# A change to a kernel

A Trainium2 kernel in raw Bass. Each change is traced through the code before it is run; then its result is given, and at the end why.

## The inputs

From the reference program:

~~~python
kernel_name = 'mk_conv_attn_hybrid_d2_conv_nhwc512_r4_eaf68a'
~~~

The reference program's inputs, by name, type and shape:

~~~text
x: float32 [16, 16, 16, 128]
L0_conv_w_qkv: float32 [1536, 128]
L0_conv_pos_embedding: float32 [15, 15]
L0_conv_w_out: float32 [128, 512]
L0_conv_b_out: float32 [128]
L1_attn_w_qkv: float32 [128, 384]
L1_attn_b_qkv: float32 [384]
L1_attn_w_out: float32 [128, 128]
L1_attn_b_out: float32 [128]
L1_ffn_router_w: float32 [8, 128]
L1_ffn_router_b: float32 [8]
L1_ffn_fc1_w: float32 [8, 512, 128]
L1_ffn_fc1_b: float32 [8, 512]
L1_ffn_fc2_w: float32 [8, 128, 256]
L1_ffn_fc2_b: float32 [8, 128]
~~~

## The kernel

This version passes the check below. Parts that the changes do not touch are left out, as marked.

~~~python
import numpy as np
import concourse.bass as bass
from concourse import mybir
from contextlib import ExitStack
B, C = 16, 128
TOK = 256
NTOK = B * TOK
H0, D0 = 16, 32
NCH = H0 * D0 // 128
WIN = 64
NWIN = TOK // WIN
H1, D1 = 8, 16
PAD1 = 32
QK1 = 2 * C
PIECES = 3
HROWS = PIECES * D1
MROW = 2 * HROWS
NPAIR = H1 // 2
W1COLS = 3 * C
E, HID, TOPK = 8, 256, 2
NFC = E * HID // 128
TS = 256
NS = TS // 128
REGION = NTOK
NULL_ROW = E * REGION
NT = (TOPK * NTOK - E) // TS + E
ROW = C + 2
WT = 4 * 128 + 2 * C + 5
STG = 4
XB = 6
YB = 3
GRP = 512
NGRP = NTOK // GRP
MAXT = NTOK // TS
AU, BU = 4, 8
GU = 10
QUAD = 4
ST_LAG = 5
PTBUFS = 8
TB = 4
RBUFS = 4
GATHER_AWAKE = 32
SCALE0 = D0 ** -0.5
SCALE1 = C ** -0.5
EPS = 1e-5
C0_DMAS, C1_DMAS, F_DMAS = (2 + NCH) * 16, 13 * 16, 16
GN_FIRST = B // 4
class Image:
    def __init__(self, j, half, par):
        self.j, self.half, self.par = j, half, par
    def cols(self, width):
        return slice(self.j * width, (self.j + 1) * width)
def wait(eng, sem, value):
    if value <= 0:
        return
    eng.wait_ge(sem, value)
def chunk_use(n):
    return n + n // NCH
def value_use(pr):
    return (NCH + 1) * pr + NCH
def turned_head(J, prev, n):
    k = n - ST_LAG
    if k >= 0:
        return [] if J is None else [(J, k)]
    return [] if prev is None else [(prev, k + BU)]
def maxima(J, prev, n):
    if n == QUAD:
        return [] if J is None else [(J, 0)]
    return [(prev, 1)] if n == 0 and prev is not None else []
def four_heads(J, n):
    return [(J, {3: 0, 5: QUAD}[n])] if J is not None and n in (3, 5) else []
def turned(J, prev, n):
    if n % 2:
        return []
    u = n // 2 - 1
    return [(x, u % AU) for x in ((J if u >= 0 else prev),) if x is not None]
def applied(J, prev, n):
    return turned(J, prev, n - 1) if n % 2 else []
def collected(J, prev, n):
    if n % 2:
        return []
    return applied(J, prev, n - 1) if n else ([] if prev is None else [(prev, 2)])
def values_made(G, A, n):
    if n % NCH:
        return []
    return [(x, (n // NCH - 1) % 2) for x in ((G if n else A),) if x is not None]
def hybrid_kernel(nc, x_tok, x_ch, w0, wo0, bo0, pos, mask, ident_d, gmat_d, sel_d, iota_d,
                  w1, bq1, bk1, bv1, wo1, bo1, rw, rb, f1, f1b, f2, f2b, out):
    f32, f32r, bf16, u32 = mybir.dt.float32, mybir.dt.float32r, mybir.dt.bfloat16, mybir.dt.uint32
    ALU, ACT, AX = mybir.AluOpType, mybir.ActivationFunctionType, mybir.AxisListType
    ctx = ExitStack()
    with ctx:
        def sb(name, shape, dt=f32):
            return ctx.enter_context(nc.sbuf_tensor(name, shape, dt))
        def sem(name):
            return ctx.enter_context(nc.semaphore(name))
        def sem2(name):
            return [sem(f"{name}{p}") for p in range(2)]
# ... lines 99 to 151 left out
        with ExitStack() as first:
            def sf(name, shape):
                return first.enter_context(nc.sbuf_tensor(name, shape, f32))
# ... lines 155 to 162 left out
        def sa_(name, shape, dt=f32):
            return attention.enter_context(nc.sbuf_tensor(name, shape, dt))
# ... lines 165 to 189 left out
        v1 = sa_("v1", [128, 2, 2, H1, PAD1])
        pa = sa_("pa", [128, AU, 8, WIN])
        mxa = sa_("mxa", [128, 2, 8])
        sma = sa_("sma", [128, 2, 8])
        rca = sa_("rca", [128, 2, 8])
# ... lines 195 to 228 left out
        slots = nc.dram_tensor("slots", (NULL_ROW + TS, ROW), f32).ap()
        ysl = nc.dram_tensor("ysl", (TOPK * NTOK + NT * TS, C), f32).ap()
        def bank(name):
            return ctx.enter_context(nc.psum_tensor(name, [128, 512], f32))
# ... lines 233 to 247 left out
        g_mm, g_ev = sem("g_mm"), sem("g_ev")
        sa_mm, sa_add, sa_max, sa_sub, sa_exp, sa_sum, sa_rcp, sa_nrm = (
            sem(n) for n in ("sa_mm", "sa_add", "sa_max", "sa_sub", "sa_exp", "sa_sum", "sa_rcp", "sa_nrm"))
        ta_mm, ta_ev, oa_mm, oa_ev = (sem(n) for n in ("ta_mm", "ta_ev", "oa_mm", "oa_ev"))
        sb_mm, sb_max, mt_mm, mt_ev, st_mm, st_exp = (
# ... lines 253 to 288 left out
        LAGS = (2, 1, 0, -1, -2, -3, -4, -5, -6)
        def peeled(i):
            return [Image(i + lag, (i + lag) // 2, (i + lag) % 2) if 0 <= i + lag < B else None for lag in LAGS]
        def pipeline(iteration, after=None):
            for i in range(-2, B + 6):
                iteration(*peeled(i))
                if after is not None:
                    after(i)
        def rows_landed(eng):
            for b in range(YB):
                eng.wait_ge(y_dma[b], 16 * NS * ((NT - 1 - b) // YB + 1))
        def projection(J, use):
            return pM if J.j < 2 and use % 2 else pG
        def projection_read(J, use):
            return J.j * GU + use - (1 if J.j < 2 else 0)
        GN_PARTS = (range(0, GN_FIRST), range(GN_FIRST, B))
# ... lines 305 to 370 left out
            def after(i):
                if i == B:
                    sp.wait_ge(sa_mm, B * AU)
                    sp.wait_ge(oa_mm, B * AU)
                    sp.dma_start(fw[:, :, 0:4 * 128], f1.rearrange("p (e k) -> p e k", e=E)).then_inc(d_fw, 16)
                    sp.dma_start(fw[:, :, 4 * 128:4 * 128 + 2 * C], f2.rearrange("p (e k) -> p e k", e=E)).then_inc(d_fw, 16)
                    sp.dma_start(fw[:, :, WT - 5:WT - 1], f1b.rearrange("p (e k) -> p e k", e=E)).then_inc(d_fw, 16)
                    sp.dma_start(fw[:, :, WT - 1], f2b.rearrange("e c -> c e"), allow_slow_non_contiguous=True)\
                      .then_inc(d_fw, 16)
# ... lines 380 to 401 left out
        def _(pool):
# ... lines 403 to 407 left out
            def group_roots(part):
                t = slice(GN_PARTS[part].start, GN_PARTS[part].stop)
                pool.wait_ge(gn_eps, part + 1)
                pool.tensor_tensor(grs[:, t], gsq[:, t], half[:, t], ALU.pow).then_inc(gn_pow, 1)
                pool.wait_ge(gn_pow, part + 1)
            group_roots(0)
            def image(j):
                return Image(j, j // 2, j % 2)
# ... lines 416 to 428 left out
            def depart(K, n):
                for J, (s, k) in departures(K, n):
                    if (s, k) == (0, 0):
                        scatter_ready(J)
                    scatter(J, s, k)
            def scatter_ready(J):
                pool.wait_ge(r_two, J.j + 1)
                pool.wait_ge(z_slot[J.par], J.half * 16 + 16)
                pool.wait_ge(q_w2, J.j + 1)
                pool.wait_ge(q_slot, J.j + 1)
            def scatter(J, s, k):
                pool.indirect_dma_start(
                    slots, bass.IndirectOffsetOnAxis(ap=slot[:, J.j % RBUFS, k, s:s + 1], axis=0),
                    rec[:, J.j % RBUFS, s, k, :], None).then_inc(slot_dma[J.j % RBUFS], 16)
            def iteration(X, G, A, M, Bm, T, R, L, K):
# ... lines 444 to 474 left out
                for n in range(8):
# ... lines 476 to 503 left out
                    if A is not None and n % 2 == 0:
                        u = n // 2
                        pool.wait_ge(sa_max, A.j * AU + (u + 1))
                        pool.tensor_tensor(pa[:, u, :, :], pa[:, u, :, :],
                                           mxa[:, u % 2, :].unsqueeze(2).to_broadcast([128, 8, WIN]),
                                           ALU.subtract).then_inc(sa_sub, 1)
                    if A is not None and n % 2 == 1:
                        u = n // 2
                        b = u % 2
                        pool.wait_ge(sa_rcp, A.j * AU + (u + 1))
                        pool.tensor_tensor(pa[:, u, :, :], pa[:, u, :, :],
                                           rca[:, b, :].unsqueeze(2).to_broadcast([128, 8, WIN]),
                                           ALU.mult).then_inc(sa_nrm, 1)
# ... lines 517 to 550 left out
        def _(a):
# ... lines 552 to 558 left out
            def iteration(X, G, A, M, Bm, T, R, L, K):
                def keys_or_queries(n):
                    a.wait_ge(g_mm, G.j * GU + (chunk_use(n) + 1))
                    if n < NCH:
                        wait(a, sa_mm, (G.j - 1) * AU)
                        a.activation(k0[:, G.par, n, :], projection(G, chunk_use(n))[:, 0:TOK], ACT.Copy).then_inc(g_ev, 1)
                    else:
                        wait(a, sa_mm, (G.j - 1) * AU)
                        if G.j < 2:
                            a.wait_ge(c_dve, (WVL, W1L)[G.j])
                        a.activation(q0[:, G.par, n - NCH, :], projection(G, chunk_use(n))[:, 0:TOK], ACT.Copy,
                                     scale=SCALE0).then_inc(g_ev, 1)
                for n in range(8):
# ... lines 572 to 621 left out
                    if A is not None and n % 2 == 1:
                        u = n // 2
                        a.wait_ge(sa_sub, A.j * AU + (u + 1))
                        a.activation(pa[:, u, :, :], pa[:, u, :, :], ACT.Exp).then_inc(sa_exp, 1)
                    if G is not None and n % 2 == 1:
                        keys_or_queries(n)
# ... lines 628 to 647 left out
                    for J, u in turned(A, M, n):
                        wait(a, ta_mm, J.j * AU + (u + 1))
                        wait(a, oa_mm, J.j * AU + (u - 1))
                        a.activation(pta[:, u % 2, :], pTA[:, :], ACT.Copy).then_inc(ta_ev, 1)
                    for J, q in maxima(Bm, T, n):
                        a.wait_ge(mt_mm, J.j * 2 + q + 1)
                        a.activation(q1[MROW:MROW + QUAD, J.par, 2 * q:2 * q + 2, :],
                                     pTB[MROW:MROW + QUAD, 0:TOK].unsqueeze(1).to_broadcast([QUAD, 2, TOK]),
                                     ACT.Copy).then_inc(mt_ev, 1)
            def after(i):
                if i == -1:
                    a.wait_ge(d_c1, C1_DMAS)
                    a.activation(w1s[:, 0:C], w1s[:, 0:C], ACT.Copy, scale=SCALE1).then_inc(c_act, 1)
                    a.wait_ge(c_act, W1S)
                    a.activation(w1h[:, :], w1s, ACT.Copy).then_inc(c_act, 1)
                    a.activation(bq1x[:, :], bq1s[:, :], ACT.Copy, scale=SCALE1).then_inc(c_act, 1)
            pipeline(iteration, after)
            a.wait_ge(ob_mm, B * BU)
            a.wait_ge(r_f, B)
            a.wait_ge(m_v, B)
            a.wait_ge(d_fw, 64)
            a.wait_ge(t_dexp, 1)
            def weights(t):
                if t >= STG:
                    a.wait_ge(y_ev, t - STG + 1)
                e = a.value_load(t_exp[0:1, t:t + 1], min_val=0, max_val=E - 1)
                a.activation(ws[:, t % STG, :], fw[:, bass.ds(e, 1), :].rearrange("p a k -> p (a k)"), ACT.Copy)\
                 .then_inc(e_w, 1)
            def gate(t):
                a.wait_ge(e_w, t + 1)
                a.wait_ge(e_h1, t + 1)
                wait(a, e_gat, t - 1)
                for c in range(2):
                    last = a.activation(sil[:, t % 2, c, :], (pSA, pSB)[t % 2][:, c * TS:(c + 1) * TS], ACT.Silu,
                                        bias=ws[:, t % STG, WT - 5 + c:WT - 4 + c])
                last.then_inc(e_sil, 1)
            def evict(t):
                a.wait_ge(e_y, t + 1)
                wait(a, y_T, t - 1)
                a.activation(yt[:, t % 2, :], (pOB, pOA)[t % 2][:, 0:TS], ACT.Identity,
                             bias=ws[:, t % STG, WT - 1:WT]).then_inc(y_ev, 1)
            weights(0)
            weights(1)
            for t in range(NT + 1):
                if t < NT:
                    gate(t)
                if t > 0:
                    evict(t - 1)
                if t + 2 < NT:
                    weights(t + 2)
            rows_landed(a)
            for g in range(NGRP):
                a.dma_start(yc[:, 1, g, :].rearrange("p (s c) -> p s c", c=C), ysl_v[1, g]).then_inc(y_in[g // 2], 16)
        @block.vector
        def _(v):
            def statistics(images, part):
                for j in images:
                    if j % 4 == 0:
                        v.wait_ge(d_x[j // 4], 16)
                    last = v.bn_stats(gst[:, j, :], xch[:, j * TOK:(j + 1) * TOK])
                last.then_inc(gn_own, 1)
                v.wait_ge(gn_own, 5 * part - 4)
                for j in images:
                    last = v.bn_aggr(gmv[:, j, :], gst[:, j, :])
                last.then_inc(gn_own, 1)
                v.wait_ge(gn_own, 5 * part - 3)
                t = slice(images.start, images.stop)
                v.tensor_tensor(gsq[:, t], gmv[:, t, 0], gmv[:, t, 0], ALU.mult).then_inc(gn_own, 1)
                v.wait_ge(gn_own, 5 * part - 2)
                v.tensor_tensor(gmv[:, t, 1], gmv[:, t, 1], gsq[:, t], ALU.add).then_inc(gn_e2, 1)
            def group_variance(images, part):
                t = slice(images.start, images.stop)
                v.wait_ge(gn_mm, part)
                v.tensor_copy(gsum[:, t, :], pOB[:, 2 * t.start:2 * t.stop].rearrange("p (b t) -> p b t", t=2))\
                 .then_inc(gn_cp, 1)
                v.wait_ge(gn_cp, part)
                v.tensor_tensor(gsq[:, t], gsum[:, t, 0], gsum[:, t, 0], ALU.mult).then_inc(gn_own, 1)
                v.wait_ge(gn_own, 5 * part - 1)
                v.tensor_tensor(gsq[:, t], gsum[:, t, 1], gsq[:, t], ALU.subtract).then_inc(gn_own, 1)
                v.wait_ge(gn_own, 5 * part)
                v.tensor_scalar(gsq[:, t], gsq[:, t], EPS, None, ALU.add).then_inc(gn_eps, 1)
            statistics(GN_PARTS[0], 1)
            group_variance(GN_PARTS[0], 1)
            v.wait_ge(c_act, W0H)
            v.tensor_tensor(w0l[:, :], w0s, w0h[:, :].bitcast(f32), ALU.subtract).then_inc(c_dve, 1)
            v.wait_ge(c_act, WVH)
            v.tensor_tensor(wvl[:, :], wvs, wvh[:, :].bitcast(f32), ALU.subtract).then_inc(c_dve, 1)
            v.wait_ge(d_mask, 16)
            v.wait_ge(d_pos, 16 * 16)
            for pr in range(2):
                for ky in range(8):
                    last = v.tensor_tensor(bias0[:, pr, :, ky], posr[:, :, 7 - ky], masks[:, pr, :, ky], ALU.add)
            last.then_inc(c_dve, 1)
            statistics(GN_PARTS[1], 2)
            v.wait_ge(z_pool, 3)
            v.tensor_scalar(later[:, :], laterf[:, :], 0.0, None, ALU.is_gt).then_inc(z_later, 1)
            def iteration(X, G, A, M, Bm, T, R, L, K):
                for n in range(8):
                    if L is not None and n == 2:
                        if L.j == 0:
                            v.wait_ge(d_f, F_DMAS)
                            v.wait_ge(z_pool, 5)
                        v.wait_ge(r_lg, L.j + 1)
                        if K is not None:
                            v.wait_ge(q_pos, K.j + 1)
                        v.tensor_tensor(lg[:, :, :], pTA[:, 0:2 * E].rearrange("p (s e) -> p s e", s=2), rbs[:, :, :],
                                        ALU.add).then_inc(r_lgev, 1)
                    if L is not None and n == 4:
                        v.wait_ge(q_top, L.j * 3 + 1)
                        wait(v, q_exp, L.j)
                        v.tensor_tensor(rdel[:, :, :], mx8[:, :, 1:2], mx8[:, :, 0:1], ALU.subtract).then_inc(q_d, 1)
                        for s in range(2):
                            last = v.max_index(ix8[:, s, :], mx8[:, s, :], lg[:, s, :])
                        last.then_inc(q_top, 1)
                    if K is not None and n == 0:
                        v.wait_ge(q_both, K.j + 1)
                        wait(v, q_pos, K.j)
                        v.tensor_tensor(ahead[:, 0, :], ahead[:, 1, :], both[:, 1 - K.par, 1, :], ALU.add).then_inc(q_fin, 1)
                        v.wait_ge(q_fin, K.j * 3 + 1)
                        v.tensor_tensor(ahead[:, 1, :], ahead[:, 0, :], both[:, K.par, 0, :], ALU.add).then_inc(q_a1, 1)
                    if K is not None and n == 1:
                        v.wait_ge(q_den, K.j + 1)
                        v.wait_ge(r_two, K.j + 1)
                        v.reciprocal(rec[:, K.j % RBUFS, :, 0, C:C + 1], rden[:, :, :]).then_inc(q_fin, 1)
                    if K is not None and n == 2:
                        v.wait_ge(q_pos, K.j + 1)
                        wait(v, q_mine, K.j)
                        v.tensor_tensor(place[:, :, :], pTA[:, 2 * E:4 * E].rearrange("p (s e) -> p s e", s=2),
                                        ebase[:, :].unsqueeze(1).to_broadcast([128, 2, E]), ALU.add).then_inc(q_place, 1)
                    if L is not None and n == 3:
                        v.wait_ge(r_lgev, L.j + 1)
                    if L is not None and n == 3:
                        for s in range(2):
                            last = v.max(mx8[:, s, :], lg[:, s, :])
                        last.then_inc(q_top, 1)
                    if K is not None and n == 4:
                        v.wait_ge(q_mine, K.j + 1)
                        v.tensor_reduce(slotf[:, :, :], mine[:, :, :, :], AX.X, ALU.add).then_inc(q_fin, 1)
                    if K is not None and n == 5:
                        v.wait_ge(q_fin, K.j * 3 + 3)
                        wait(v, slot_dma[K.j % RBUFS], K.j // RBUFS * 64)
                        v.tensor_copy(slot[:, K.j % RBUFS, :, :], slotf[:, :, :]).then_inc(q_slot, 1)
                    if M is not None and n == 3:
                        v.wait_ge(m_o, M.j + 1)
                        v.wait_ge(m_xb, M.j + 1)
                        wait(v, m_tb, M.j)
                        v.tensor_tensor(t1[:, :, :], pM[:, 0:TOK].rearrange("p (s c) -> p s c", s=2),
                                        xt[:, M.par, :, :], ALU.add).then_inc(m_t, 1)
                        v.wait_ge(m_t, M.j + 1)
                        for s in range(2):
                            last = v.bn_stats(st1[:, s, :], t1[:, s, :])
                        last.then_inc(m_st, 1)
                    if R is not None and n == 2:
                        v.wait_ge(r_o, R.j + 1)
                        v.wait_ge(m_tb, R.j + 1)
                        wait(v, res_dma, R.j * 16)
                        v.tensor_tensor(t2[:, :, :], pOB[:, 0:TOK].rearrange("p (s c) -> p s c", s=2),
                                        t1b[:, R.j % TB, :, :], ALU.add).then_inc(r_t, 1)
                    if K is not None and n == 2:
                        v.wait_ge(q_fin, K.j * 3 + 2)
                        v.tensor_tensor(rec[:, K.j % RBUFS, :, 1, C:C + 1], rec[:, K.j % RBUFS, :, 0, C:C + 1], rexp[:, :, :],
                                        ALU.mult).then_inc(q_w2, 1)
                    if T is not None and n == 7:
                        heads = pOB[:, :].rearrange("p (s h e) -> p s h e", s=2, e=PAD1)
                        v.wait_ge(ot_mm, T.j + 1)
                        v.reciprocal(rco[:, :, :], heads[:, :, :, D1]).then_inc(ot_rcp, 1)
                        wait(v, on_mm, T.j)
                        v.wait_ge(ot_rcp, T.j + 1)
                        v.tensor_tensor(on1[:, :, :, :], heads[:, :, :, 0:D1],
                                        rco[:, :, :].unsqueeze(3).to_broadcast([128, 2, H1, D1]), ALU.mult).then_inc(ot_nrm, 1)
                    if M is not None and n == 3:
                        v.wait_ge(m_st, M.j + 1)
                    if Bm is not None:
                        bank = (pSB, pSA)[n % 2]
                        v.wait_ge(sb_mm, Bm.j * BU + (n + 1))
                        r = MROW + n // 2 % 2 * 2
                        if Bm.j == 0:
                            v.wait_ge(z_pool, 8)
                        v.tensor_reduce(mxb[:, Bm.par, n // QUAD, n % 2, r:r + 2],
                                        bank[:, :].rearrange("p (a k) -> p a k", a=2), AX.X,
                                        ALU.max, negate=True).then_inc(sb_max, 1)
                    if M is not None and n == 6:
                        v.wait_ge(m_qhi, M.j + 1)
                        v.scalar_tensor_tensor(kst1[:, 1, :], pM[:, 0:TOK], bk1s[:, 0:1], kst1[:, 0, :].bitcast(f32),
                                               ALU.add, ALU.subtract).then_inc(m_klo, 1)
                        v.scalar_tensor_tensor(qst1[:, 2, :], pM[:, TOK:2 * TOK], bq1x[:, 0:1], qst1[:, 0, :].bitcast(f32),
                                               ALU.add, ALU.subtract).then_inc(m_qlo, 1)
                    if M is not None and n == 3:
                        for s in range(2):
                            last = v.bn_aggr(mv1[:, s, :], st1[:, s, :])
                        last.then_inc(m_ag, 1)
                        v.wait_ge(m_ag, M.j + 1)
                        v.tensor_scalar(rs1[:, :], mv1[:, :, 1], EPS, None, ALU.add).then_inc(m_eps, 1)
                    if R is not None and n == 4:
                        wait(v, r_two, R.j - 1)
                        v.wait_ge(r_pow, R.j + 1)
                        for s in range(2):
                            last = v.tensor_scalar(tn2[:, R.par, s, :], t2[:, s, :],
                                                   mv2[:, s, 0:1], rs2[:, s:s + 1], ALU.subtract, ALU.mult)
                        last.then_inc(r_tn, 1)
                    if A is not None and n % 4 == 0:
                        if A.j == 0 and n == 0:
                            v.wait_ge(c_dve, BIAS)
                        for u, bank in ((n // 2, pSA), (n // 2 + 1, pOA)):
                            v.wait_ge(sa_mm, A.j * AU + (u + 1))
                            wait(v, ta_mm, (A.j - 1) * AU + (u + 1))
                            v.tensor_tensor(pa[:, u, :, :].rearrange("p (r c) k -> p r c k", r=2),
                                            bank[:, :].rearrange("p (r c k) -> p r c k", r=2, c=NCH),
                                            bias0[:, :, :, :].rearrange("p r x y -> p r (x y)").unsqueeze(2)
                                            .to_broadcast([128, 2, NCH, WIN]), ALU.add).then_inc(sa_add, 1)
                    if A is not None and n % 4 == 0:
                        u = n // 2
                        b = u % 2
                        v.wait_ge(sa_add, A.j * AU + (u + 1))
                        wait(v, sa_sub, A.j * AU + (u - 1))
                        v.tensor_reduce(mxa[:, b, :], pa[:, u, :, :], AX.X, ALU.max).then_inc(sa_max, 1)
                    if M is not None and n == 5:
                        v.wait_ge(m_hi, M.j + 1)
                        v.tensor_tensor(t1l[:, :], pM[:, 0:TOK], t1h[:, :].bitcast(f32),
                                        ALU.subtract).then_inc(m_lo, 1)
                    if A is not None and n % 2 == 1:
                        u = n // 2
                        b = u % 2
                        v.wait_ge(sa_exp, A.j * AU + (u + 1))
                        v.tensor_reduce(sma[:, b, :], pa[:, u, :, :], AX.X, ALU.add).then_inc(sa_sum, 1)
                    if R is not None and n == 2:
                        v.wait_ge(r_t, R.j + 1)
                        for s in range(2):
                            last = v.bn_stats(st2[:, s, :], t2[:, s, :])
                        last.then_inc(r_st, 1)
                        v.wait_ge(r_st, R.j + 1)
                    if A is not None and n % 2 == 1:
                        v.wait_ge(sa_sum, A.j * AU + (u + 1))
                        wait(v, sa_nrm, A.j * AU + (u - 1))
                        v.reciprocal(rca[:, b, :], sma[:, b, :]).then_inc(sa_rcp, 1)
                    if A is not None and n % 4 == 1:
                        u = n // 2 + 1
                        b = u % 2
                        v.wait_ge(sa_add, A.j * AU + (u + 1))
                        wait(v, sa_sub, A.j * AU + (u - 1))
                        v.tensor_reduce(mxa[:, b, :], pa[:, u, :, :], AX.X, ALU.max).then_inc(sa_max, 1)
                    if R is not None and n == 2:
                        for s in range(2):
                            last = v.bn_aggr(mv2[:, s, :], st2[:, s, :])
                        last.then_inc(r_ag, 1)
                    if R is not None and n == 2:
                        v.wait_ge(r_ag, R.j + 1)
                        v.tensor_scalar(rs2[:, :], mv2[:, :, 1], EPS, None, ALU.add).then_inc(r_eps, 1)
                    if M is not None and n == 3:
                        wait(v, m_T, M.j)
                        v.wait_ge(m_pow, M.j + 1)
                        for s in range(2):
                            last = v.tensor_scalar(tn1[:, s, :], t1[:, s, :],
                                                   mv1[:, s, 0:1], rs1[:, s:s + 1], ALU.subtract, ALU.mult)
                        last.then_inc(m_tn, 1)
                    if L is not None and n == 5:
                        v.wait_ge(q_top, L.j * 3 + 2)
                        if K is not None:
                            v.wait_ge(q_mine, K.j + 1)
                        v.tensor_tensor(chose[:, :, :, :], iota[:, :].unsqueeze(1).unsqueeze(1).to_broadcast([128, 2, 2, E]),
                                        ix8[:, :, 0:2].rearrange("p s k -> p k s").unsqueeze(3).to_broadcast([128, 2, 2, E]),
                                        ALU.is_equal).then_inc(q_top, 1)
                    if L is not None and n == 7:
                        v.wait_ge(q_exp, L.j + 1)
                        v.tensor_scalar(rden[:, :, :], rexp[:, :, :], 1.0, None, ALU.add).then_inc(q_den, 1)
            def after(i):
                if i == -1:
                    v.wait_ge(c_act, W1H)
                    v.tensor_tensor(w1l[:, :], w1s, w1h[:, :].bitcast(f32), ALU.subtract).then_inc(c_dve, 1)
                    group_variance(GN_PARTS[1], 2)
            pipeline(iteration, after)
            v.wait_ge(ob_mm, B * BU)
            v.wait_ge(q_a1, B)
            v.tensor_tensor(total[:, :], ahead[:, 1, :], both[:, (B - 1) % 2, 1, :], ALU.add).then_inc(t_tot, 1)
            v.wait_ge(z_pool, 6)
            v.tensor_scalar(upto[:, :, :], upto[:, :, :], 0.0, None, ALU.is_ge).then_inc(t_chain, 1)
            v.wait_ge(t_mm, 1)
            v.tensor_copy(cnt[:, :], pM[:, 0:E]).then_inc(t_cnt, 1)
            v.wait_ge(t_cnt, 1)
            v.tensor_tensor(over[:, :, :], cnt[:, :].unsqueeze(2).to_broadcast([128, E, MAXT]),
                            step_n[:, :].unsqueeze(1).to_broadcast([128, E, MAXT]), ALU.is_gt).then_inc(t_chain, 1)
            v.wait_ge(t_chain, 2)
            v.tensor_reduce(tiles_e[:, :], over[:, :, :], AX.X, ALU.add).then_inc(t_chain, 1)
            v.wait_ge(t_chain, 3)
            v.tensor_tensor(sums_e[:, :, :], tiles_e[:, :].unsqueeze(1).to_broadcast([128, E, E]), upto[:, :, :],
                            ALU.mult).then_inc(t_chain, 1)
            v.wait_ge(t_chain, 4)
            v.tensor_reduce(ends_e[:, :], sums_e[:, :, :], AX.X, ALU.add).then_inc(t_chain, 1)
            v.wait_ge(t_chain, 5)
            v.tensor_tensor(past[:, :, :], tile_n[:, :].unsqueeze(2).to_broadcast([128, NT, E]),
                            ends_e[:, :].unsqueeze(1).to_broadcast([128, NT, E]), ALU.is_ge).then_inc(t_chain, 1)
            v.wait_ge(t_chain, 6)
            v.tensor_reduce(of_e[:, :], past[:, :, :], AX.X, ALU.add).then_inc(t_chain, 1)
            v.tensor_tensor(pastn[:, :, :], past[:, :, :], tiles_e[:, :].unsqueeze(1).to_broadcast([128, NT, E]),
                            ALU.mult).then_inc(t_chain, 1)
            v.wait_ge(t_chain, 7)
            v.tensor_scalar(t_exp[:, :], of_e[:, :], float(E - 1), None, ALU.min).then_inc(t_dexp, 1)
            v.wait_ge(t_chain, 8)
            v.tensor_reduce(begun[:, :], pastn[:, :, :], AX.X, ALU.add).then_inc(t_chain, 1)
            v.wait_ge(t_chain, 9)
            v.tensor_tensor(within[:, :], tile_n[:, :], begun[:, :], ALU.subtract).then_inc(t_chain, 1)
            v.wait_ge(t_chain, 10)
            v.tensor_scalar(within[:, :], within[:, :], float(TS), None, ALU.mult).then_inc(t_chain, 1)
            v.wait_ge(t_chain, 11)
            v.scalar_tensor_tensor(first_row[:, :], of_e[:, :], float(REGION), within[:, :], ALU.mult, ALU.add)\
             .then_inc(t_chain, 1)
            v.wait_ge(t_chain, 12)
            v.tensor_scalar(t_row[:, :], first_row[:, :], float(NULL_ROW), None, ALU.min).then_inc(t_drow, 1)
            def use_of_tiles():
                v.tensor_tensor(own[:, :, :], iota[:, :].unsqueeze(1).to_broadcast([128, NT, E]),
                                of_e[:, :].unsqueeze(2).to_broadcast([128, NT, E]), ALU.is_equal).then_inc(t_chain, 1)
                v.wait_ge(t_chain, 13)
                v.tensor_tensor(ownn[:, :, :], own[:, :, :], cnt[:, :].unsqueeze(1).to_broadcast([128, NT, E]),
                                ALU.mult).then_inc(t_chain, 1)
                v.wait_ge(t_chain, 14)
                v.tensor_reduce(left[:, :], ownn[:, :, :], AX.X, ALU.add).then_inc(t_chain, 1)
                v.wait_ge(t_chain, 15)
                v.tensor_tensor(left[:, :], left[:, :], within[:, :], ALU.subtract).then_inc(t_chain, 1)
                v.wait_ge(t_chain, 16)
                v.tensor_tensor(valid[:, :, :], left[:, :].unsqueeze(2).to_broadcast([128, NT, NS]),
                                row_n[:, :].unsqueeze(1).to_broadcast([128, NT, NS]), ALU.is_gt).then_inc(t_chain, 1)
                v.wait_ge(t_chain, 17)
                v.tensor_tensor(unused[:, :, :], valid[:, :, :], spare[:, :, :],
                                ALU.mult).then_inc(t_chain, 1)
                v.wait_ge(t_chain, 18)
                v.tensor_tensor(unused[:, :, :], spare[:, :, :], unused[:, :, :],
                                ALU.subtract).then_inc(t_valid, 1)
            def tokens(t):
                v.wait_ge(e_xT, t + 1)
                wait(v, e_h2, t - 1)
                v.tensor_copy(xs[:, t % 2, :], pG[:, 0:TS]).then_inc(e_x, 1)
            def gated(t):
                v.wait_ge(e_h2, t + 1)
                v.wait_ge(e_sil, t + 1)
                wait(v, e_y, t - 1)
                for c in range(2):
                    last = v.scalar_tensor_tensor(act[:, t % 2, c, :], (pTA, pTB)[t % 2][:, c * TS:(c + 1) * TS],
                                                  ws[:, t % STG, WT - 3 + c:WT - 2 + c], sil[:, t % 2, c, :],
                                                  ALU.add, ALU.mult)
                last.then_inc(e_gat, 1)
            def rows_out(t):
                v.wait_ge(x_dma[t % XB], 16 * (t // XB + 1))
                wait(v, y_dma[t % YB], 16 * NS * (t // YB))
                wait(v, e_dst, 2 * t)
                v.tensor_tensor(dsf[:, :], xt2[:, t % XB, :, C + 1].bitcast(u32), valid[:, t, :], ALU.mult)\
                 .then_inc(e_dst, 1)
                v.wait_ge(e_dst, 2 * t + 1)
                v.tensor_tensor(dst[:, t % YB, :], dsf[:, :], unused[:, t, :], ALU.add).then_inc(e_dst, 1)
            def weighted(t):
                v.wait_ge(y_T, t + 1)
                v.tensor_tensor(yo[:, t % YB, :, :], pM[:, 0:TS].rearrange("p (s c) -> p s c", s=NS),
                                xt2[:, t % XB, :, C:C + 1].to_broadcast([128, NS, C]), ALU.mult).then_inc(y_w, 1)
            v.wait_ge(t_dexp, 1)
            tokens(0)
            use_of_tiles()
            v.wait_ge(t_valid, 1)
            for t in range(NT + 2):
                if t + 1 < NT:
                    tokens(t + 1)
                if 0 <= t - 2:
                    rows_out(t - 2)
                if t < NT:
                    gated(t)
                if 0 <= t - 2:
                    weighted(t - 2)
            for g in range(NGRP):
                if g == 0:
                    v.wait_ge(res_dma, 16 * B)
                v.wait_ge(y_in[g // 2], 64)
                v.tensor_tensor(yc[:, 0, g, :], yc[:, 0, g, :], res2[:, g * GRP:(g + 1) * GRP], ALU.add).then_inc(o_one, 1)
                if g % 2 == 1:
                    v.wait_ge(o_one, g + 1)
                    v.tensor_tensor(yc[:, 0, g, :], yc[:, 0, g, :], yc[:, 1, g, :], ALU.add).then_inc(o_odd, 1)
        @block.tensor
        def _(pe):
            def split_product(out_, wh, wl, xh, xl):
                pe.matmul(out_, wh, xh, start=True, stop=False)
                pe.matmul(out_, wl, xh, start=False, stop=False)
                return pe.matmul(out_, wh, xl, start=False, stop=True)
            def keep_awake(bank, count):
                for _ in range(count):
                    pe.matmul(bank[:, :], w0h[:, 0:128], w0h[:, 0:512], start=True, stop=True)
            def group_means(part):
                images = GN_PARTS[part]
                pe.wait_ge(gn_e2, part + 1)
                pe.matmul(pOB[:, 2 * images.start:2 * images.stop], gmat,
                          gmv[:, images.start:images.stop, :].rearrange("p b t -> p (b t)"),
                          start=True, stop=True).then_inc(gn_mm, 1)
            pe.wait_ge(d_gm, 16)
            group_means(0)
            def iteration(X, G, A, M, Bm, T, R, L, K):
                def keys_or_queries(n):
                    if n == 0:
                        if G.j == 0:
                            pe.wait_ge(c_act, W0H)
                            keep_awake(pSB, 6)
                        pe.wait_ge(x_l, G.j + 1)
                        if G.j == 0:
                            pe.wait_ge(c_dve, W0L)
                        if G.j == 1:
                            pe.wait_ge(gn_cp, 1)
                            group_means(1)
                    wait(pe, g_ev, projection_read(G, chunk_use(n)))
                    c = NCH + n if n < NCH else n - NCH
                    split_product(projection(G, chunk_use(n))[:, 0:TOK], w0h[:, c * 128:(c + 1) * 128], w0l[:, c * 128:(c + 1) * 128],
                                  xnh[:, G.par, :], xnl[:, G.par, :]).then_inc(g_mm, 1)
                for n in range(8):
                    if A is not None and M is not None and Bm is None:
                        keep_awake(pSB, 1)
                    if G is None and Bm is not None and M is not None:
                        if n > 0 or A is None:
                            pe.wait_ge(g_ev, B * GU)
                            keep_awake(pG, 2)
                    elif A is None and R is not None and (T is not None or n in (3, 5)):
                        keep_awake(pG, 4)
                    if Bm is not None:
                        if n % 2 == 0:
                            pe.wait_ge(kq_dma[Bm.par][n // 2], Bm.half * 48 + 48)
                        wait(pe, sb_max, Bm.j * BU + (n - 1))
                        if A is not None and n % 2 == 1:
                            pe.wait_ge(sa_add, A.j * AU + (n // 2 + 1))
                        if R is not None and n == 6:
                            pe.wait_ge(r_f, R.j + 1)
                        pe.matmul((pSB, pSA)[n % 2][:, :], q1[0:MROW, Bm.par, n // 2, n % 2 * 128:(n % 2 + 1) * 128],
                                  kbd1[Bm.par][0:MROW, n // 2, :, :].rearrange("p a k -> p (a k)"), start=True, stop=True)\
                          .then_inc(sb_mm, 1)
                    if R is not None and n == 5:
                        pe.wait_ge(r_tn, R.j + 1)
                        if Bm is not None:
                            pe.wait_ge(sb_max, Bm.j * BU + n)
                        for s in range(2):
                            mm = pe.transpose(pSB[:, s * 128:(s + 1) * 128], tn2[:, R.par, s, :], ident[:, :])
                        mm.then_inc(r_T, 1)
                    if A is not None and n % 4 == 0:
                        u = n // 2
                        if u == 0:
                            pe.wait_ge(g_ev, A.j * GU + (chunk_use(2 * NCH - 1) + 1))
                        wait(pe, sa_add, A.j * AU + u)
                        wait(pe, oa_ev, A.j * AU - 1 if u == 0 else A.j * AU + 1)
                        if Bm is not None:
                            wait(pe, sb_max, Bm.j * BU + n)
# ... lines 1089 to 1133 left out
                    for J, u in applied(A, M, n):
# ... lines 1135 to 1138 left out
                        if A is not None and n % 4 == 1:
                            pe.wait_ge(sa_add, A.j * AU + n // 2 + 2)
                        for w in range(NWIN):
                            for jj in range(2):
# ... lines 1143 to 1162 left out
                    for J, u in turned(A, M, n):
# ... lines 1164 to 1171 left out
                        for jj in range(4):
                            mm = pe.transpose(pTA[:, jj * 128:(jj + 1) * 128],
                                              pa[:, u, 2 * jj:2 * jj + 2, :].rearrange("p h k -> p (h k)"),
                                              ident[:, :])
                        mm.then_inc(ta_mm, 1)
# ... lines 1177 to 1242 left out
            def turn_tokens(t):
                pe.wait_ge(x_dma[t % XB], 16 * (t // XB + 1))
                wait(pe, e_x, t)
                for n in range(NS):
                    mm = pe.transpose(pG[:, n * 128:(n + 1) * 128], xt2[:, t % XB, n, 0:C], ident[:, :])
                mm.then_inc(e_xT, 1)
            def hidden(t, first_piece, bank, done):
                for c in range(2):
                    w = slice((first_piece + c) * 128, (first_piece + c + 1) * 128)
                    mm = pe.matmul(bank[:, c * TS:(c + 1) * TS], ws[:, t % STG, w], xs[:, t % 2, :],
                                   start=True, stop=True)
                mm.then_inc(done, 1)
            def projected(t):
                y = (pOB, pOA)[t % 2]
                pe.wait_ge(e_gat, t + 1)
                wait(pe, y_ev, t - 1)
                for c in range(2):
                    w = slice(4 * 128 + c * C, 4 * 128 + (c + 1) * C)
                    mm = pe.matmul(y[:, 0:TS], ws[:, t % STG, w], act[:, t % 2, c, :], start=(c == 0), stop=(c == 1))
                mm.then_inc(e_y, 1)
            def turn_rows(t):
                pe.wait_ge(y_ev, t + 1)
                if t == 0:
                    pe.wait_ge(t_cnt, 1)
                wait(pe, y_w, t)
                for n in range(NS):
                    mm = pe.transpose(pM[:, n * 128:(n + 1) * 128], yt[:, t % 2, n * 128:(n + 1) * 128], ident[:, :])
                mm.then_inc(y_T, 1)
# ... lines 1271 to 1287 left out
def kernel(x, L0_conv_w_qkv, L0_conv_pos_embedding, L0_conv_w_out, L0_conv_b_out, L1_attn_w_qkv, L1_attn_b_qkv,
# ... lines 1289 to 1292 left out
    def host(a):
        return np.asarray(a)
# ... lines 1295 to 1308 left out
    iota = np.tile(np.arange(E, dtype=np.float32), (128, 1))
    def padded(a):
        a = a.reshape((H1, D1) + a.shape[1:])
        return np.concatenate([a, np.zeros_like(a)], axis=1).reshape((H1 * PAD1,) + a.shape[2:])
    w1 = host(L1_attn_w_qkv)
    bq = host(L1_attn_b_qkv)
    def twice(a):
        a = a.reshape(a.shape[:-1] + (2, 1, 64))
        return np.concatenate([a, a], axis=-2).reshape(a.shape[:-3] + (QK1,))
# ... lines 1318 to 1344 left out
    args = [nc.dram_tensor(n, a.shape, mybir.dt.from_np(a.dtype), kind="ExternalInput").ap()
            for n, a in arrays.items()]
    out = nc.dram_tensor("out_dram", (NTOK, C), mybir.dt.float32, kind="ExternalOutput").ap()
# ... lines 1348 to 1352 left out
~~~

## The check

Each version is built for the chip and then run in the instruction-level simulator with its race detector on. The run must end, and the outputs must be finite and agree with the reference within bounds. A version can fail by a data race, a semaphore race, a deadlock, NaN or inf, wrong values, a read of memory that it has not written, or a refusal by the build. The simulator fills memory that was never written with NaN and refuses most reads of bytes that still belong to an earlier tile.

## Change 1, to the kernel above

~~~diff
--- before.py
+++ after.py
@@ -855,7 +855,7 @@
                                             bank[:, :].rearrange("p (r c k) -> p r c k", r=2, c=NCH),
                                             bias0[:, :, :, :].rearrange("p r x y -> p r (x y)").unsqueeze(2)
                                             .to_broadcast([128, 2, NCH, WIN]), ALU.add).then_inc(sa_add, 1)
-                    if A is not None and n % 4 == 0:
+                    if A is not None and n % 2 == 0:
                         u = n // 2
                         b = u % 2
                         v.wait_ge(sa_add, A.j * AU + (u + 1))
@@ -880,12 +880,6 @@
                         v.wait_ge(sa_sum, A.j * AU + (u + 1))
                         wait(v, sa_nrm, A.j * AU + (u - 1))
                         v.reciprocal(rca[:, b, :], sma[:, b, :]).then_inc(sa_rcp, 1)
-                    if A is not None and n % 4 == 1:
-                        u = n // 2 + 1
-                        b = u % 2
-                        v.wait_ge(sa_add, A.j * AU + (u + 1))
-                        wait(v, sa_sub, A.j * AU + (u - 1))
-                        v.tensor_reduce(mxa[:, b, :], pa[:, u, :, :], AX.X, ALU.max).then_inc(sa_max, 1)
                     if R is not None and n == 2:
                         for s in range(2):
                             last = v.bn_aggr(mv2[:, s, :], st2[:, s, :])
~~~

### Trace

1. Hunk one alters the guard on the first `mxa` maximum block from `n % 4 == 0` to `n % 2 == 0`, with `u = n // 2` and `b = u % 2`. It touches `pa`, `mxa`, `sa_add`, `sa_sub` and `sa_max`. Hunk two removes the block at `n % 4 == 1` (`u = n // 2 + 1`), with its waits on `sa_add` and `sa_sub`, its reduce and its increment of `sa_max`. No PSUM bank, shape or tile size changes.

2. Are the same units reduced, once each and in the same order? Before: n=0 gives u=0, n=1 gives u=1, n=4 gives u=2, n=5 gives u=3. After: n=0, 2, 4, 6 give u=0, 1, 2, 3. Each image still adds AU=4 to `sa_max`, in order 0, 1, 2, 3. For A.j=0 the values after each are 1, 2, 3, 4; for A.j=7 they are 29 to 32; for A.j=15, 61 to 64. Counts agree with the pool's `pool.wait_ge(sa_max, A.j * AU + (u + 1))`.

3. Which waits leave with the removed block? `v.wait_ge(sa_add, A.j * AU + (u + 1))` and `wait(v, sa_sub, A.j * AU + (u - 1))`. The widened block holds both with the same expressions. For u=1 they require `sa_add` ≥ 4j+2 and `sa_sub` ≥ 4j; for u=3, `sa_add` ≥ 4j+4 and `sa_sub` ≥ 4j+2. The adds for u=0,1 stand at n=0 and those for u=2,3 at n=4, before the maxima at n=2 and n=6. The read-after-write on `pa` therefore keeps its semaphore.

4. Can a later maximum overwrite an `mxa` slot still being read? u=3 uses slot 1, last read by the pool's subtract of u=1; the wait at 4j+2 covers subtracts 0 and 1. u=1 of the next image uses slot 1 after u=3 of the previous; the wait at 4j covers all four earlier subtracts. `sa_sub` grows only from the pool's one printed sequence, so the values are unambiguous.

5. Can `pa[:, u]` be changed while the moved reduce reads it? The in-place subtract waits for `sa_max` of that same u. The exponential waits for `sa_sub`, the row sum for `sa_exp`, the normalisation for `sa_rcp`. The chain from the moved read to every later writer in that image remains. The next image's add to `pa[:, u]` waits on `ta_mm`; the left-out transpose lines would have to hold its wait on normalisation, and they are untouched.

6. Does the delay close a cycle at n=2? The vector queue at n=1 waits for `sa_exp` ≥ 4j+1, which needs only subtract 0, fed by the maximum at n=0. The pool at n=1 needs `sa_rcp` 4j+1, supplied at vector n=1. The pool's subtract at n=2 needs `sa_max` 4j+2, now supplied at vector n=2. ScalarE needs subtract 1 only at n=3, and vector needs that exponential only at n=3. So the printed softmax loop advances.

7. Could an earlier vector wait within n=2 need the pool past subtract 1? Ahead of the maximum stand `r_lg`, `q_pos`, an old `q_mine`, `r_o`, `m_tb`, `res_dma`, `q_fin` and `sb_mm`. `q_fin` 3K+2 is incremented by vector at n=1. The printed `sb_mm` matmul at PE n=2 waits on `kq_dma` and on `sb_max` through n=0. `r_pow` is waited only at n=4. Producers of `r_lg`, `q_pos`, `r_o` and `m_tb` are left out; no printed line ties them to subtract 1.

8. Same question at n=6. Vector first waits for `sb_mm` 8j+7 and, for M, `m_qhi`. PE n=6 waits for `r_f` when R exists. A cycle would need `r_f` or `m_qhi` to come from ScalarE after its n=7 exponential, or from the pool after subtract 3. Their producers are left out, so this stays unproven. The printed `r_tn` at n=4 and the transpose at PE n=5 put `r_T` ahead of subtract 3. The exponential at ScalarE n=5 needs subtract 2, fed by the maximum at n=4.

9. Operand legality: the reduce runs on VectorE over SBUF with unchanged shapes. At n=2 its neighbours are the sum of squares for R and `sb_max` work on other buffers; at n=6 the `kst1`/`qst1` work. None shares `pa` or `mxa`.

10. Weighing: order, counts and hazards are preserved. The riskiest access is the later read of `pa` for u=3 at n=6, closed by the pool's `sa_max` wait at A.j*AU+(u+1). The residual risk is a deadlock through an unprinted producer at n=2 or n=6. The forecast is a pass.

Verdict before the run: it passes the check (chance of passing: 88 in 100).

### Result

The version passed the check. It also gave the right result on a Trainium2 chip.

## Why change 1 passed

A near version deadlocked:

~~~text
DeadlockException: Deadlock detected!
simulate(): machine quiescent with 38 timeline(s) still parked — deadlock:
  core 0 I-1092: parked on SemWait { wait: SyncWait { sync_type: semaphore, id: 133, ant_name: Some("sa_max"), wait_mode: sem_ge_imm, wait_value: Some(1), wait_reg: None }, receive_overhead_ns: 35 }
  core 0 I-2405: parked on SemWait { wait: SyncWait { sync_type: semaphore, id: 134, ant_name: Some("sa_sub"), wait_mode: sem_ge_imm, wait_value: Some(1), wait_reg: None }, receive_overhead_ns: 8 }
[cut]
~~~

From that version to this one:

~~~diff
--- before.py
+++ after.py
@@ -846,10 +846,4 @@
                                                    mv2[:, s, 0:1], rs2[:, s:s + 1], ALU.subtract, ALU.mult)
                         last.then_inc(r_tn, 1)
-                    if A is not None and n % 2 == 0:
-                        u = n // 2
-                        b = u % 2
-                        v.wait_ge(sa_add, A.j * AU + (u + 1))
-                        wait(v, sa_sub, A.j * AU + (u - 1))
-                        v.tensor_reduce(mxa[:, b, :], pa[:, u, :, :], AX.X, ALU.max).then_inc(sa_max, 1)
                     if A is not None and n % 4 == 0:
                         if A.j == 0 and n == 0:
@@ -862,4 +856,10 @@
                                             bias0[:, :, :, :].rearrange("p r x y -> p r (x y)").unsqueeze(2)
                                             .to_broadcast([128, 2, NCH, WIN]), ALU.add).then_inc(sa_add, 1)
+                    if A is not None and n % 2 == 0:
+                        u = n // 2
+                        b = u % 2
+                        v.wait_ge(sa_add, A.j * AU + (u + 1))
+                        wait(v, sa_sub, A.j * AU + (u - 1))
+                        v.tensor_reduce(mxa[:, b, :], pa[:, u, :, :], AX.X, ALU.max).then_inc(sa_max, 1)
                     if M is not None and n == 5:
                         v.wait_ge(m_hi, M.j + 1)
~~~

The rule, read from the code: each vector wait blocks everything issued after it on that queue, so an increment that the queue itself supplies must stand before the wait for it. The widened maximum waits `v.wait_ge(sa_add, A.j * AU + (u + 1))`, and `sa_add` is raised in print only by vector's own `ALU.add` under `n % 4 == 0`. That block stands above the maximum, so at n=0 it has issued the adds for u=0 and u=1, and at n=4 those for u=2 and u=3. The maxima at n=2 and n=6 find their increments already issued.

The near version put the same maximum block above the add. For A.j=0, n=0, vector then waits for `sa_add` ≥ 1 before reaching the add that would raise it. Its printed message shows waits for `sa_max` ≥ 1 and `sa_sub` ≥ 1. These match the pool's subtract and ScalarE's exponential, starved downstream. The `sa_add` wait itself is not in the printed part, so vector as the root is read from the moved lines.

Slot reuse also holds: `wait(v, sa_sub, A.j * AU + (u - 1))` travels with the block, so the subtract that read `mxa[:, u % 2, :]` two units earlier has completed before the overwrite.

The trace in hindsight. Step 3 decided it: the adds for u=0,1 and u=2,3 precede the maxima at n=2 and n=6. Steps 2 and 4 add the counts and the slot guard. The order inside n=0 and n=4, where add and maximum share a trip, was not stated, and that is the order the near version breaks.

Step 9 is false in "the sum of squares for R": at n=2 the printed R work is the `t2` add, `bn_stats`, `bn_aggr` and the `EPS` add, on `t2`, `st2`, `mv2` and `rs2`. Step 7's list of waits ahead of the maximum is incomplete: vector also waits there for `d_f` and `z_pool` when `L.j == 0`, and for `z_pool` when `Bm.j == 0`.

Step 5 left a wait on normalisation open in unprinted lines, and steps 7 and 8 left producers open there. The finished run settles the feared cycle at n=2 and n=6 for the simulator, and the correct chip result is consistent with it.

To carry over. When a guard is widened on a block that waits for an increment from its own queue, check on each trip, including the one they share, that the incrementing block is issued first, and that the slot-reuse wait moves with the overwrite of the slot.
